# A change to a kernel

A Trainium2 kernel in raw Bass. Each change is traced through the code before it is run; then its result is given, and at the end why.

## The inputs

From the reference program:

~~~python
kernel_name = 'mk_flamingo_gated_d1_seqx_r4_1e13eb'
~~~

The reference program's inputs, by name, type and shape:

~~~text
x: float32 [2, 1024, 256]
ctx_1024: float32 [2, 77, 256]
g_xattn: float32 [1]
g_ffn: float32 [1]
L0_xattn_Wq: float32 [256, 512]
L0_xattn_Wk: float32 [256, 512]
L0_xattn_Wv: float32 [256, 512]
L0_xattn_Wo: float32 [512, 256]
L0_xattn_bo: float32 [256]
L0_ffn_w1: float32 [1024, 256]
L0_ffn_b1: float32 [1024]
L0_ffn_w2: float32 [256, 1024]
L0_ffn_b2: float32 [256]
~~~

## The kernel

This version passes the check below. Parts that the changes do not touch are left out, as marked.

~~~python
from contextlib import ExitStack
import concourse.bass as bass
from concourse import mybir
ALU = mybir.AluOpType
ACT = mybir.ActivationFunctionType
AX = mybir.AxisListType
F32 = mybir.dt.float32
BF16 = mybir.dt.bfloat16
F32R = mybir.dt.float32r
I8 = mybir.dt.int8
P = 128
B, N, D = 2, 1024, 256
M = 77
H, HD = 8, 64
INNER = H * HD
F = 1024
DK = D // P
PAIRS = H // 2
HALF = H // 2 * M
HM = H * M
MP = 2 * M
MW = 80
HMP = H * MW
MC = HMP // P
FC = F // P
TB = N // P
TILES = B * TB
TP = TILES // 2
SCALE = float(HD) ** -0.5
EPS = 1e-5
AQ, WQ = 16.0, 64.0
WARM = 6
FIRST_OF = tuple(range(0, TILES, 2))
BIAS_IN = {TILES - 5: (TILES - 9, TILES - 8), TILES - 4: (TILES - 7, TILES - 6), TILES - 3: (TILES - 5, TILES - 4),
           TILES - 2: (TILES - 3,), TILES - 1: (TILES - 2,)}
K_LAST = TILES - 4
HEAD0 = 1
WIN = 32
FLANK = WIN // 2
WINDOWS = HMP // 2 // WIN
EVEN = ((0, 0), (1, 0), (2, 0), (3, 1)), ((4, 1), (5, 2), (2, 1), (7, 2)), ((8, 3), (9, 3), (6, 2), (7, 3))
ODD = ((2, 0), (3, 1), (0, 0), (1, 0)), ((2, 1), (7, 2), (4, 1), (5, 2)), ((6, 2), (7, 3), (8, 3), (9, 3))
assert HEAD0 + M <= MW and HMP % P == 0 and 2 * MW == 5 * WIN and P == 4 * WIN
PARTS = ((0, 0), (0, 1), (1, 0))
def flamingo_kernel(nc, x, ctx_in, g_xattn, g_ffn, wq, wk, wv, wo, bo, w1, b1, w2, b2, out):
    x_v = x.rearrange("b (p t) d -> p b t d", p=P)
    out_v = out.rearrange("b (p t) d -> p b t d", p=P)
    with ExitStack() as stack:
        def sb(name, shape, dt=F32):
            return stack.enter_context(nc.sbuf_tensor(name, shape, dt))
        def ps(name, shape):
            return stack.enter_context(nc.psum_tensor(name, shape, F32))
        def sem(name):
            return stack.enter_context(nc.semaphore(name))
        x_sb = sb("x_sb", [P, TILES, D])
        ctx_sb = sb("ctx_sb", [M, B, D])
        wq_sb = sb("wq_sb", [P, DK, INNER])
        wk_sb = sb("wk_sb", [P, DK, INNER])
        wv_sb = sb("wv_sb", [P, DK, INNER])
        wo_sb = sb("wo_sb", [P, PAIRS, D])
# ... lines 61 to 80 left out
        w1T = sb("w1T", [P, DK, F], BF16)
        w2T = sb("w2T", [P, FC, D], BF16)
        b1q = sb("b1q", [P, FC], I8)
        b1z = sb("b1z", [P, FC])
        b2q = sb("b2q", [P, D], I8)
        b2_gated = sb("b2_gated", [P, D])
        tg = sb("tg", [P, 2])
        st1 = sb("st1", [P, TILES, 6])
        mv1 = sb("mv1", [P, TILES, 2])
        ve1 = sb("ve1", [P, TILES])
        rstd1 = sb("rstd1", [P, TILES])
        xn = sb("xn", [P, 2, D])
        xT = sb("xT", [P, 2, 2, DK, P], F32R)
        mx = sb("mx", [P, 2, H])
        probs = sb("probs", [P, 2, HMP])
        den = sb("den", [P, 2, H])
        rden = sb("rden", [P, 2, H])
        pT = sb("pT", [P, 2, 2, HMP], F32R)
        st2 = sb("st2", [P, 2, 6])
        mv2 = sb("mv2", [P, 2, 2])
        ve2 = sb("ve2", [P, 2, 1])
        rstd2 = sb("rstd2", [P, 2, 1])
        nm2 = sb("nm2", [P, 2, 1])
        yq = sb("yq", [P, 2, D], I8)
        x2T = sb("x2T", [P, TP, DK, 2, P], BF16)
        hid_q = sb("hid_q", [P, 4, 512], I8)
        hid = sb("hid", [P, TP, FC, 2, P], BF16)
        sc_ps = ps("sc_ps", [P, 2, 512])
        tr_ps = ps("tr_ps", [P, 1024])
        h_ps = ps("h_ps", [P, 2, 512])
        of_ps = ps("of_ps", [P, 2, 512])
        pT_ps = tr_ps[:, 0:HMP]
        xT_ps = tr_ps[:, HMP:HMP + D]
        attn_ps = of_ps[:, 0, 0:D]
        yT_ps = of_ps[:, 0, D:D + P // 2]
        ffn_ps = of_ps[:, 1, 0:D]
        wT_ps = of_ps[:, 1, :]
        tr_banks = tr_ps[:, :].rearrange("p (a m) -> p a m", a=2)
        sc_v = sc_ps[:, :, 0:HALF].rearrange("p a (h m) -> p a h m", m=M)
        yT_last = {T: sc_ps[:, T % 2, 0:P // 2] for T in range(TILES - 4, TILES)}
        ffn_last = {TILES - 5: of_ps[:, 0, 0:D], TILES - 4: tr_ps[:, 0:D], TILES - 3: tr_ps[:, 512:512 + D],
                    TILES - 2: sc_ps[:, 0, 0:D], TILES - 1: sc_ps[:, 1, 0:D]}
        def yT_of(T):
            return yT_last[T] if T in yT_last else yT_ps
        def ffn_of(T):
            return ffn_last[T] if T in ffn_last else ffn_ps
        def values_of(j):
            return vz[:, :, 2 * j:2 * j + 2, FLANK + HEAD0:FLANK + HEAD0 + M].rearrange("p b c m -> p c b m")
        def probs_v(T):
            return probs[:, T % 2, :].rearrange("p (h m) -> p h m", m=MW)[:, :, HEAD0:HEAD0 + M]
        k_banks = tr_banks, sc_ps
        q_banks = of_ps[:, 0, 0:D], of_ps[:, 1, 0:D], h_ps[:, 0, 0:D], h_ps[:, 1, 0:D]
        v_banks = of_ps[:, 1, 0:2 * MP], tr_ps[:, 0:2 * MP]
        def values_psum(j):
            return v_banks[j].rearrange("p (c b m) -> p c b m", c=2, b=B)
        a_banks = {(0, 0): of_ps, (1, 0): sc_ps, (0, 1): tr_banks, (1, 1): h_ps}
        def a_psum_of(c, half, b):
            return a_banks[c, half][:, :, 0:2 * MP].rearrange("p q (j b m) -> p q j b m", j=2, b=B)[:, :, :, b, :]
        def a_part(a, half):
            return a.rearrange("p (q j m) -> p q j m", q=2, m=M)[:, :, 2 * half:2 * half + 2, :]
        a_units = ((0, 0), (1, 0), (0, 1), (1, 1))
        def u_of(b, n, part):
            first, end = ((0, 2), (3, 5), (2, 3))[n]
            return u_sb[:, part, MC * b + first:MC * b + end, :].rearrange("p c n -> p (c n)")
        u_banks = {(0, 0): h_ps[:, 0, :], (0, 1): h_ps[:, 1, :], (0, 2): ffn_ps,
                   (1, 0): h_ps[:, 0, :], (1, 1): h_ps[:, 1, :], (1, 2): ffn_ps}
# ... lines 147 to 153 left out
            "zeroed", "ident_set", "consts", "vz_zero", "pad_set"))
        ctxT_psum, ctxT_ready = sem("ctxT_psum"), sem("ctxT_ready")
        k_psum, k01_ready, k23_ready = sem("k_psum"), sem("k01_ready"), sem("k23_ready")
        wqT_psum, wqT_even, wqT_odd = sem("wqT_psum"), sem("wqT_even"), sem("wqT_odd")
        a_psum, a_high, a_ready = sem("a_psum"), sem("a_high"), sem("a_ready")
        a1_copied, a1_high, a1_low = sem("a1_copied"), sem("a1_high"), sem("a1_low")
        u_copied, u_low_pool = sem("u_copied"), sem("u_low_pool")
        v_psum, v01_ready, v23_ready = sem("v_psum"), sem("v01_ready"), sem("v23_ready")
        u_psum, u_high, u_ready = sem("u_psum"), sem("u_high"), sem("u_ready")
        tg_ready, bo_high, bo_low, bo_rows = sem("tg_ready"), sem("bo_high"), sem("bo_low"), sem("bo_rows")
        w1_rounded, w2_rounded, wT_psum, w1T_ready, w2T_ready = (sem(n) for n in (
            "w1_rounded", "w2_rounded", "wT_psum", "w1T_ready", "w2T_ready"))
        b1_step, b1_ready, b2_step, b2_ready = sem("b1_step"), sem("b1_ready"), sem("b2_step"), sem("b2_ready")
        st1_done, mv1_ready, ve1_ready, rstd1_ready = (sem(n) for n in (
            "st1_done", "mv1_ready", "ve1_ready", "rstd1_ready"))
        xn_first, xn_ready, xT_psum, xT_high, xT_ready = sem("xn_first"), sem("xn_ready"), sem("xT_psum"), sem("xT_high"), sem("xT_ready")
        scores_ready, max_ready, centered, exp_done = sem("scores_ready"), sem("max_ready"), sem("centered"), sem("exp_done")
        den_ready, rden_ready, probs_ready = sem("den_ready"), sem("rden_ready"), sem("probs_ready")
        pT_psum, pT_high, pT_low = sem("pT_psum"), sem("pT_high"), sem("pT_low")
        attn_psum, x1_ready = sem("attn_psum"), sem("x1_ready")
        st2_done, mv2_ready, ve2_ready, rstd2_ready = (sem(n) for n in (
            "st2_done", "mv2_ready", "ve2_ready", "rstd2_ready"))
        ve2_dve = sem("ve2_dve")
        yq_ready, yT_psum, x2T_ready = sem("yq_ready"), sem("yT_psum"), sem("x2T_ready")
        hid_psum, hid_rounded, hid_ready = sem("hid_psum"), sem("hid_rounded"), sem("hid_ready")
        hid_rounded_dve, hid_ready_dve = sem("hid_rounded_dve"), sem("hid_ready_dve")
        bias_added = sem("bias_added")
        ffn_psum, result_ready, stored = sem("ffn_psum"), sem("result_ready"), sem("stored")
        block = stack.enter_context(nc.Block())
        def live(T):
            return 0 <= T < TILES
        @block.sync
        def _(sp):
            sp.dma_start(ctx_sb[:, 0, :], ctx_in[0, :, :]).then_inc(ctx_in_sb, 16)
            sp.dma_start(wk_sb[:, 0, :], wk[0:P, :]).then_inc(wk_in[0], 16)
            sp.dma_start(wq_sb[:, :, :], wq.rearrange("(c p) n -> p c n", p=P)).then_inc(wq_in, 16)
            sp.dma_start(x_sb[:, 0:2, :], x_v[:, 0, 0:2, :]).then_inc(x_in[0], 16)
            sp.dma_start(wv_sb[:, :, :], wv.rearrange("(c p) n -> p c n", p=P)).then_inc(wv_in, 16)
            sp.dma_start(x_sb[:, 2:4, :], x_v[:, 0, 2:4, :]).then_inc(x_in[1], 16)
            sp.dma_start(x_sb[:, 4:6, :], x_v[:, 0, 4:6, :]).then_inc(x_in[2], 16)
            sp.dma_start(wo_sb[:, :, :], wo.rearrange("(c p) n -> p c n", p=P)).then_inc(wo_in, 16)
            sp.dma_start(bo_sb[:, :], bo.rearrange("(a n) -> a n", a=1)).then_inc(bo_in, 16)
            sp.dma_start(g_sb[:, 0:1], g_xattn.rearrange("(a n) -> a n", a=1).to_broadcast([P, 1])).then_inc(g_in, 16)
            sp.dma_start(g_sb[:, 1:2], g_ffn.rearrange("(a n) -> a n", a=1).to_broadcast([P, 1])).then_inc(g_in, 16)
            sp.dma_start(w1_sb[:, :, :].rearrange("p (q e) d -> p q e d", e=2),
                         w1.rearrange("(q p e) d -> p q e d", p=P, e=2)).then_inc(w1_in, 16)
            sp.dma_start(x_sb[:, 6:8, :], x_v[:, 0, 6:8, :]).then_inc(x_in[3], 16)
            sp.dma_start(b1_sb[:, :].rearrange("p (q e) -> p q e", e=2),
                         b1.rearrange("(q p e) -> p q e", p=P, e=2)).then_inc(b1_in, 16)
            sp.dma_start(b2_sb[:, :], b2.rearrange("(a n) -> a n", a=1).to_broadcast([P, D])).then_inc(b2_in, 16)
            sp.dma_start(x_sb[:, 8:16, :], x_v[:, 1, :, :]).then_inc(x_in[4], 16)
            sp.dma_start(w2_sb[:, :, :], w2.rearrange("(c p) n -> p c n", p=P)).then_inc(w2_in, 16)
            for p in range(TP - 1):
                b, t = 2 * p // TB, 2 * p % TB
                sp.wait_ge(result_ready, 2 * p + 2)
                sp.dma_start(out_v[:, b, t:t + 2, :], x_sb[:, 2 * p:2 * p + 2, :]).then_inc(stored, 16)
            for T in range(TILES - 2, TILES):
                sp.wait_ge(result_ready, T + 1)
                sp.dma_start(out_v[:, T // TB, T % TB, :], x_sb[:, T, :]).then_inc(stored, 16)
            sp.wait_ge(stored, 16 * (TP + 1))
        @block.gpsimd
        def _(pool):
            nc.gpsimd.memset(ident[:, :], 0.0).then_inc(zeroed, 1)
            pool.wait_ge(zeroed, 1)
            nc.gpsimd.affine_select(out=ident[:, :], in_=ident[:, :], compare_op=ALU.not_equal, fill=1.0, base=0,
                                    pattern=[[-1, P]], channel_multiplier=1).then_inc(ident_set, 1)
            pool.wait_ge(ident_set, 1)
            nc.gpsimd.tensor_copy(ident_b[:, :], ident[:, :]).then_inc(consts, 1)
            nc.gpsimd.memset(mhalf[:, :], -0.5).then_inc(consts, 1)
            def rstd_first(first, end):
                t = slice(first, end)
                pool.wait_ge(mv1_ready, end)
                if first == 0:
                    pool.wait_ge(consts, 2)
                nc.gpsimd.tensor_scalar(ve1[:, t], mv1[:, t, 1], EPS, 1.0, ALU.add, ALU.mult).then_inc(ve1_ready, 1)
                pool.wait_ge(ve1_ready, len([T for T in FIRST_OF if T <= first]))
                nc.gpsimd.tensor_tensor(rstd1[:, t], ve1[:, t], mhalf[:, 0:end - first], ALU.pow).then_inc(rstd1_ready, end - first)
            def softmax_scale(T):
                pool.wait_ge(rden_ready, T + 1)
                nc.gpsimd.tensor_tensor(probs_v(T), probs_v(T), rden[:, T % 2, :].unsqueeze(2).to_broadcast([P, H, M]),
                                        ALU.mult).then_inc(probs_ready, 1)
            def normalise_second(T):
                i = T % 2
                if T == TILES - 1:
                    pool.wait_ge(ve2_dve, 2)
                else:
                    pool.wait_ge(mv2_ready, T + 1)
                    variance_second(T)
                nc.gpsimd.tensor_tensor(rstd2[:, i, :], ve2[:, i, :], mhalf[:, 0:1], ALU.pow).then_inc(rstd2_ready, 1)
                if T + 2 == TILES - 1:
                    softmax_scale(T + 2)
                pool.wait_ge(rstd2_ready, T + 1)
                if T >= 2:
                    pool.wait_ge(yT_psum, T - 1)
                nc.gpsimd.tensor_scalar(yq[:, i, :], x_sb[:, T, :], nm2[:, i, 0:1], rstd2[:, i, 0:1],
                                        ALU.add, ALU.mult).then_inc(yq_ready, 1)
            def variance_second(T):
                i = T % 2
                nc.gpsimd.tensor_scalar(ve2[:, i, :], mv2[:, i, 1:2], EPS, 1.0 / (AQ * AQ), ALU.add, ALU.mult).then_inc(ve2_ready, 1)
                nc.gpsimd.tensor_scalar(nm2[:, i, :], mv2[:, i, 0:1], -1.0, 1.0, ALU.mult, ALU.mult).then_inc(ve2_ready, 1)
                pool.wait_ge(ve2_ready, 2 * T + 2)
            def a1_parts(c):
                pool.wait_ge(a1_copied, 3 + c)
                nc.gpsimd.tensor_copy(a_sb[:, 0, 1, c, :], a1_whole[:, c, :]).then_inc(a1_high, 1)
                pool.wait_ge(a1_high, c + 1)
                nc.gpsimd.tensor_tensor(a_sb[:, 1, 1, c, :], a1_whole[:, c, :], a_sb[:, 0, 1, c, :].bitcast(F32),
                                        ALU.subtract).then_inc(a1_low, 1)
            def u_low(b, n):
                pool.wait_ge(u_high, 3 * b + n + 1)
                pool.wait_ge(u_copied, 1 if b == 0 else 2 + n)
                nc.gpsimd.tensor_tensor(u_of(b, n, 1), u_whole[:, n, :], u_of(b, n, 0).bitcast(F32),
                                        ALU.subtract).then_inc(u_low_pool, 1)
            def bias_parts():
                pool.wait_ge(bo_in, 16)
                nc.gpsimd.tensor_copy(bo_parts[:, 0, :], bo_sb[:, :]).then_inc(bo_high, 1)
                pool.wait_ge(bo_high, 1)
                nc.gpsimd.tensor_tensor(bo_parts[:, 1, :], bo_sb[:, :], bo_parts[:, 0, :].bitcast(F32),
                                        ALU.subtract).then_inc(bo_low, 1)
            def bias_rows(b):
                if b == 0:
                    pool.wait_ge(bo_low, 1)
                    pool.wait_ge(u_ready, 1)
                else:
                    pool.wait_ge(u_low_pool, 2)
                nc.gpsimd.tensor_copy(u_sb[0:1, :, MC * b, :], bo_parts[:, :, :].bitcast(F32)).then_inc(bo_rows, 1)
            def hidden_widen(k, n):
                p, half = k // 2, k % 2
                pool.wait_ge(hid_rounded, 2 * k + 1 + n if k <= K_LAST else K_LAST + k + 2)
                c = 4 * half + 2 * n
                nc.gpsimd.tensor_copy(hid[:, p, c:c + 2, :, :].rearrange("p c i r -> p (c i r)"),
                                      hid_q[:, (2 * k + n) % 4, :]).then_inc(hid_ready, 1)
            def hidden_bias():
                pool.wait_ge(b1_in, 16)
                nc.gpsimd.tensor_scalar(b1q[:, :], b1_sb[:, :], WQ, 1.0, ALU.mult, ALU.mult).then_inc(b1_step, 1)
                pool.wait_ge(b1_step, 1)
                nc.gpsimd.tensor_scalar(b1z[:, :], b1q[:, :], AQ / WQ, 1.0, ALU.mult, ALU.mult).then_inc(b1_ready, 1)
            def output_bias():
                pool.wait_ge(b2_in, 16)
                nc.gpsimd.tensor_scalar(b2q[:, :], b2_sb[:, :], WQ, 1.0, ALU.mult, ALU.mult).then_inc(b2_step, 1)
                pool.wait_ge(b2_step, 1)
                pool.wait_ge(tg_ready, 1)
                nc.gpsimd.tensor_scalar(b2_gated[:, :], b2q[:, :], 1.0 / WQ, tg[:, 1:2], ALU.mult, ALU.mult).then_inc(b2_ready, 1)
            def add_bias(T):
                if T == 0:
                    pool.wait_ge(b2_ready, 1)
                pool.wait_ge(yq_ready, T + 1)
                nc.gpsimd.tensor_tensor(x_sb[:, T, :], x_sb[:, T, :], b2_gated[:, :], ALU.add).then_inc(bias_added, 1)
            rstd_first(0, 2)
            a1_parts(0)
            rstd_first(2, 4)
            bias_parts()
            softmax_scale(0)
            bias_rows(0)
            u_low(0, 1)
            hidden_bias()
            for s in range(TILES):
                if live(s - 1):
                    normalise_second(s - 1)
                if live(s + 2):
                    softmax_scale(s + 1)
                if s == 0:
                    a1_parts(1)
                if s % 2 == 1 and s < TILES - 4:
                    rstd_first(s + 3, s + 5)
                if s == 1:
                    output_bias()
                if s in (2, 3):
                    u_low(1, s - 2)
                if s == 6:
                    bias_rows(1)
                if s >= 4:
                    hidden_widen(s - 4, 0)
                    hidden_widen(s - 4, 1)
                for T in BIAS_IN.get(s, (s - 4,) if live(s - 4) else ()):
                    add_bias(T)
            normalise_second(TILES - 1)
            hidden_widen(K_LAST + 1, 0)
            add_bias(TILES - 1)
            hidden_widen(K_LAST + 2, 0)
            hidden_widen(K_LAST + 3, 0)
        @block.scalar
        def _(act):
            def xT_copy(T):
                act.wait_ge(xT_psum, T + 1)
                nc.scalar.copy(xT[:, T % 2, 0, :, :].rearrange("p c n -> p (c n)"), xT_ps).then_inc(xT_high, 1)
            def minus_centred(T):
                act.wait_ge(mv1_ready, T + 1)
                act.wait_ge(xT_psum, T - 1)
                nc.scalar.activation(xn[:, T % 2, :], x_sb[:, T, :], ACT.Identity, bias=mv1[:, T, 0:1],
                                     scale=-1.0).then_inc(xn_ready, 1)
            def exponentials(T):
                act.wait_ge(rstd1_ready, T + 1)
                act.wait_ge(centered, T + 1)
                nc.scalar.activation(probs_v(T), probs_v(T), ACT.Exp, scale=rstd1[:, T:T + 1]).then_inc(exp_done, 1)
            def a_copy(n):
                c, half = a_units[n]
                act.wait_ge(a_psum, n + 1)
                nc.scalar.copy(a_part(a_sb[:, 0, 0, c, :], half), a_psum_of(c, half, 0)).then_inc(a_high, 1)
            def a1_copy(n):
                c, half = a_units[n]
                act.wait_ge(a_psum, n + 1)
                if half == 1:
                    act.wait_ge(a_ready, n + 1)
                nc.scalar.copy(a_part(a1_whole[:, c, :], half), a_psum_of(c, half, 1)).then_inc(a1_copied, 1)
            def u_copy_whole(b, n):
                act.wait_ge(u_psum, 3 * b + n + 1)
                if (b, n) == (1, 1):
                    act.wait_ge(u_low_pool, 1)
                nc.scalar.copy(u_whole[:, n, :], u_banks[b, n]).then_inc(u_copied, 1)
            def u_copy(b, n):
                act.wait_ge(u_psum, 3 * b + n + 1)
                nc.scalar.copy(u_of(b, n, 0), u_banks[b, n]).then_inc(u_high, 1)
            def pT_copy(T):
                act.wait_ge(pT_psum, T + 1)
                nc.scalar.copy(pT[:, T % 2, 0, :], pT_ps).then_inc(pT_high, 1)
            def hidden_round(k, n):
                p, half = k // 2, k % 2
                act.wait_ge(hid_psum, 2 * k + n + 1)
                if k == K_LAST + 2:
                    act.wait_ge(hid_ready_dve, 1)
                elif k == K_LAST + 3:
                    act.wait_ge(hid_ready, 2 * K_LAST + 1)
                elif k >= 2:
                    act.wait_ge(hid_ready, 2 * k + n - 3)
                for c in range(2):
                    chunk = 4 * half + 2 * n + c
                    ins = nc.scalar.activation(hid_q[:, (2 * k + n) % 4, D * c:D * c + D], h_ps[:, n, D * c:D * c + D],
                                               ACT.Relu, bias=b1z[:, chunk:chunk + 1])
                ins.then_inc(hid_rounded, 1)
            def rowsT_second(T):
                act.wait_ge(yT_psum, T + 1)
                nc.scalar.copy(x2T[:, T // 2, :, T % 2, :],
                               yT_of(T).bitcast(I8).rearrange("p (r c) -> p c r", c=DK)).then_inc(x2T_ready, 1)
            def round_weights(w_in, w_sb, w_q, done):
                act.wait_ge(w_in, 16)
                src, dst = w_sb[:, :, :].rearrange("p a b -> p (a b)"), w_q[:, :, :].rearrange("p a b -> p (a b)")
                for h in range(2):
                    nc.scalar.activation(dst[:, 1024 * h:1024 * h + 1024], src[:, 1024 * h:1024 * h + 1024], ACT.Copy,
                                         scale=WQ).then_inc(done, 1)
            def w1T_copy():
                act.wait_ge(wT_psum, 1)
                src = wT_ps.bitcast(I8).rearrange("p (n c) -> p c n", c=DK)
                for c in range(DK):
                    nc.scalar.activation(w1T[:, c, :], src[:, c, :], ACT.Copy, scale=1 / WQ).then_inc(w1T_ready, 1)
            def w2T_copy():
                act.wait_ge(wT_psum, 2)
                src = wT_ps.bitcast(I8).rearrange("p (q n e) -> p e q n", q=4, e=2)
                dst = w2T[:, :, :].rearrange("p (q e) n -> p e q n", e=2)
                for e in range(2):
                    nc.scalar.activation(dst[:, e, :, :], src[:, e, :, :], ACT.Copy, scale=1 / (WQ * AQ)).then_inc(w2T_ready, 1)
            act.dma_start(ctx_sb[:, 1, :], ctx_in[1, :, :]).then_inc(ctx_in_sb, 16)
            act.dma_start(wk_sb[:, 1, :], wk[P:2 * P, :]).then_inc(wk_in[1], 16)
# ... lines 406 to 422 left out
            a1_copy(3)
            act.wait_ge(vz_zero, 1)
            act.wait_ge(v_psum, 1)
            nc.scalar.copy(values_of(0), values_psum(0)).then_inc(v01_ready, 1)
            minus_centred(2)
            minus_centred(3)
            act.wait_ge(v_psum, 2)
            nc.scalar.copy(values_of(1), values_psum(1)).then_inc(v23_ready, 1)
            xT_copy(2)
            exponentials(0)
            u_copy(0, 0)
            u_copy(0, 1)
            u_copy_whole(0, 1)
            u_copy(0, 2)
            minus_centred(4)
            act.wait_ge(g_in, 32)
            nc.scalar.activation(tg[:, :], g_sb[:, :], ACT.Tanh).then_inc(tg_ready, 1)
            for s in range(TILES):
                if live(s + 1):
                    exponentials(s + 1)
                pT_copy(s)
                if live(s + 3):
                    xT_copy(s + 3)
                if s in (3, 4):
                    rowsT_second(s - 2)
                if live(s + 4) and s > 0:
                    minus_centred(s + 4)
                if s in (2, 5):
                    rowsT_second(s - 2)
                if s == 0:
                    round_weights(w1_in, w1_sb, w1q, w1_rounded)
                if s == 1:
                    w1T_copy()
                if s == 4:
                    act.wait_ge(b1_ready, 1)
                if s >= 4:
                    hidden_round(s - 4, 0)
                if s >= 6:
                    rowsT_second(s - 2)
                if s >= 4:
                    hidden_round(s - 4, 1)
                if s == 2:
                    for n in range(2):
                        u_copy(1, n)
                        u_copy_whole(1, n)
                if s == 3:
                    u_copy(1, 2)
# ... lines 470 to 478 left out
            hidden_round(K_LAST + 3, 0)
        @block.vector
        def _(dve):
            nc.vector.memset(vz[:, :, :, :], 0.0).then_inc(vz_zero, 1)
            for i in range(2):
                pads = probs[:, i, :].rearrange("p (h m) -> p h m", m=MW)
                nc.vector.memset(pads[:, :, HEAD0 + M:MW], 0.0).then_inc(pad_set, 1)
                nc.vector.memset(pads[:, 1:H, 0:HEAD0], 0.0).then_inc(pad_set, 1)
                nc.vector.memset(pads[:, 0, 0:HEAD0], 1.0).then_inc(pad_set, 1)
            def stats_first(first, end):
                dve.wait_ge(x_in[min(first, TB) // 2], 16)
                for T in range(first, end):
                    nc.vector.bn_stats(st1[:, T, :], x_sb[:, T, :]).then_inc(st1_done, 1)
                for T in range(first, end):
                    dve.wait_ge(st1_done, T + 1)
                    nc.vector.bn_aggr(mv1[:, T, :], st1[:, T, :]).then_inc(mv1_ready, 1)
            def center(T):
                i = T % 2
                dve.wait_ge(scores_ready, T + 1)
                nc.vector.tensor_reduce(mx[:, i, :].rearrange("p (a h) -> p a h", a=2), sc_v, AX.X,
                                        ALU.max).then_inc(max_ready, 1)
                dve.wait_ge(max_ready, T + 1)
                if T >= 2:
                    dve.wait_ge(pT_psum, T - 1)
                nc.vector.tensor_tensor(probs_v(T).rearrange("p (a h) m -> p a h m", a=2), sc_v,
                                        mx[:, i, :].rearrange("p (a h) -> p a h", a=2).unsqueeze(3)
                                        .to_broadcast([P, 2, H // 2, M]), ALU.subtract).then_inc(centered, 1)
            def denominators(T):
                i = T % 2
                dve.wait_ge(exp_done, T + 1)
                nc.vector.tensor_reduce(den[:, i, :], probs_v(T), AX.X,
                                        ALU.add).then_inc(den_ready, 1)
                dve.wait_ge(den_ready, T + 1)
                nc.vector.reciprocal(rden[:, i, :], den[:, i, :]).then_inc(rden_ready, 1)
            def a_low(n):
                c, half = a_units[n]
                dve.wait_ge(a_high, n + 1)
                if half == 0:
                    dve.wait_ge(a1_copied, n + 1)
                nc.vector.tensor_tensor(a_part(a_sb[:, 1, 0, c, :], half), a_psum_of(c, half, 0),
                                        a_part(a_sb[:, 0, 0, c, :], half).bitcast(F32), ALU.subtract).then_inc(a_ready, 1)
            def u_low(b, n):
                dve.wait_ge(u_high, 3 * b + n + 1)
                nc.vector.tensor_tensor(u_of(b, n, 1), u_banks[b, n], u_of(b, n, 0).bitcast(F32), ALU.subtract).then_inc(u_ready, 1)
            def rowsT_low(T):
                i = T % 2
                dve.wait_ge(xT_high, T + 1)
                nc.vector.tensor_tensor(xT[:, i, 1, :, :].rearrange("p c n -> p (c n)"), xT_ps,
                                        xT[:, i, 0, :, :].rearrange("p c n -> p (c n)").bitcast(F32),
                                        ALU.subtract).then_inc(xT_ready, 1)
            def probsT_low(T):
                dve.wait_ge(pT_high, T + 1)
                if live(T + 3):
                    dve.wait_ge(xT_high, T + 4)
                nc.vector.tensor_tensor(pT[:, T % 2, 1, :], pT_ps, pT[:, T % 2, 0, :].bitcast(F32),
                                        ALU.subtract).then_inc(pT_low, 1)
            def residual(T):
                dve.wait_ge(attn_psum, T + 1)
                nc.vector.scalar_tensor_tensor(out=x_sb[:, T, :], in0=attn_ps, scalar=tg[:, 0:1], in1=x_sb[:, T, :],
                                               op0=ALU.mult, op1=ALU.add).then_inc(x1_ready, 1)
            def stats_second(T):
                dve.wait_ge(x1_ready, T + 1)
                nc.vector.bn_stats(st2[:, T % 2, :], x_sb[:, T, :]).then_inc(st2_done, 1)
                dve.wait_ge(st2_done, T + 1)
                nc.vector.bn_aggr(mv2[:, T % 2, :], st2[:, T % 2, :]).then_inc(mv2_ready, 1)
            def result(T):
                dve.wait_ge(bias_added, T + 1)
                dve.wait_ge(ffn_psum, T + 1)
                nc.vector.scalar_tensor_tensor(out=x_sb[:, T, :], in0=ffn_of(T), scalar=tg[:, 1:2], in1=x_sb[:, T, :],
                                               op0=ALU.mult, op1=ALU.add).then_inc(result_ready, 1)
            def hidden_round(k):
                dve.wait_ge(hid_psum, 2 * k + 2)
                if k == K_LAST + 1:
                    dve.wait_ge(hid_ready, 2 * K_LAST)
                else:
                    dve.wait_ge(hid_ready_dve, k - K_LAST)
                for c in range(2):
                    chunk = 4 * (k % 2) + 2 + c
                    ins = nc.vector.tensor_scalar(hid_q[:, (2 * k + 1) % 4, D * c:D * c + D], h_ps[:, 1, D * c:D * c + D],
                                                  b1z[:, chunk:chunk + 1], 0.0, ALU.add, ALU.max)
                ins.then_inc(hid_rounded_dve, 1)
            def hidden_widen(k, n):
                if k == K_LAST:
                    dve.wait_ge(hid_rounded, 2 * k + n + 1)
                else:
                    dve.wait_ge(hid_rounded_dve, k - K_LAST)
                c = 4 * (k % 2) + 2 * n
                nc.vector.tensor_copy(hid[:, k // 2, c:c + 2, :, :].rearrange("p c i r -> p (c i r)"),
                                      hid_q[:, (2 * k + n) % 4, :]).then_inc(hid_ready_dve, 1)
            for j in range(1, PAIRS, 2):
                dve.wait_ge(wqT_psum, j + 1)
                nc.vector.tensor_scalar(wqT[:, j, :], q_banks[j], -SCALE, 1.0, ALU.mult, ALU.mult).then_inc(wqT_odd, 1)
            dve.wait_ge(k_psum, 2)
            nc.vector.tensor_copy(kT[:, 2:4, :], k_banks[1][:, :, 0:MP]).then_inc(k23_ready, 1)
            stats_first(0, 2)
            for T in range(2):
                dve.wait_ge(mv1_ready, T + 1)
                nc.vector.tensor_scalar(xn[:, T, :], x_sb[:, T, :], mv1[:, T, 0:1], -1.0, ALU.subtract,
                                        ALU.mult).then_inc(xn_first, 1)
            for n in range(len(a_units)):
                a_low(n)
            dve.wait_ge(xT_high, 2)
            nc.vector.tensor_tensor(xT[:, :, 1, :, :].rearrange("p i c n -> p i (c n)"),
                                    of_ps[:, 0, :].rearrange("p (i n) -> p i n", i=2),
                                    xT[:, :, 0, :, :].rearrange("p i c n -> p i (c n)").bitcast(F32),
                                    ALU.subtract).then_inc(xT_ready, 2)
            stats_first(2, 4)
            center(0)
            rowsT_low(2)
            stats_first(4, 5)
            denominators(0)
            u_low(0, 0)
            center(1)
            u_low(0, 2)
            stats_first(5, 6)
            dve.wait_ge(tg_ready, 1)
            for s in range(TILES):
                if live(s - 1):
                    residual(s - 1)
                    stats_second(s - 1)
                if live(s + 1):
                    denominators(s + 1)
                probsT_low(s)
                if live(s + 3):
                    rowsT_low(s + 3)
                if s == 4:
                    u_low(1, 2)
                if live(s - 6):
                    result(s - 6)
                if 1 <= s and live(s + 5):
                    stats_first(s + 5, s + 6)
                if live(s + 2):
                    center(s + 2)
            residual(TILES - 1)
            stats_second(TILES - 1)
            last = (TILES - 1) % 2
            dve.wait_ge(mv2_ready, TILES)
            nc.vector.tensor_scalar(ve2[:, last, :], mv2[:, last, 1:2], EPS, 1.0 / (AQ * AQ), ALU.add, ALU.mult).then_inc(ve2_dve, 1)
            nc.vector.tensor_scalar(nm2[:, last, :], mv2[:, last, 0:1], -1.0, 1.0, ALU.mult, ALU.mult).then_inc(ve2_dve, 1)
            hidden_widen(K_LAST, 0)
            result(TILES - 6)
            hidden_widen(K_LAST, 1)
            hidden_round(K_LAST + 1)
            hidden_widen(K_LAST + 1, 1)
            result(TILES - 5)
            hidden_round(K_LAST + 2)
            hidden_widen(K_LAST + 2, 1)
            result(TILES - 4)
            hidden_round(K_LAST + 3)
            hidden_widen(K_LAST + 3, 1)
            for T in range(TILES - 3, TILES):
                result(T)
        @block.tensor
        def _(pe):
            def warm_up(cols):
                nc.tensor.matmul(of_ps[:, 1, 0:cols], nc.const_aps.tensor(1.0, [P, P], BF16),
                                 nc.const_aps.tensor(1.0, [P, cols], BF16), start=True, stop=True)
            def keysT(w, done, pairs, bank):
                for j in pairs:
                    at = MP * (j % 2)
                    for c in range(DK):
                        ins = nc.tensor.matmul(bank[:, at:at + MP], w[:, c, P * j:P * j + P], ctxT[:, c, :],
                                               start=(c == 0), stop=(c == DK - 1))
                ins.then_inc(done, 1)
            def keys(c, pairs):
                for j in pairs:
                    ins = nc.tensor.matmul(k_banks[j // 2][:, j % 2, 0:MP], wk_sb[:, c, P * j:P * j + P], ctxT[:, c, :],
                                           start=(c == 0), stop=(c == DK - 1))
                if c == DK - 1:
                    ins.then_inc(k_psum, 1)
            def score_weights(c, half):
                for j in range(2 * half, 2 * half + 2):
                    for q in range(2):
                        rows, at = slice(HD * q, HD * q + HD), MP * (j % 2)
                        ins = nc.tensor.matmul(a_banks[c, half][:, q, at:at + MP], wqT[rows, j, P * c:P * c + P],
                                               kT[rows, j, :], start=True, stop=True, tile_position=(HD * q, 0))
                ins.then_inc(a_psum, 1)
            def output_window(b, q, w, j):
                rows, at = slice(HD * q, HD * q + HD), FLANK + WIN * w - MW * j
                chunk, row = (WINDOWS * q + w) // 4, WIN * ((WINDOWS * q + w) % 4)
                bank, col = ((0, 0), (0, D), (2, 0), (1, 0), (1, D))[chunk]
                two = w % 5 == 2
                return nc.tensor.matmul(u_banks[b, bank][row:row + WIN, col:col + D], vz[rows, b, j, at:at + WIN],
                                        wo_sb[rows, j, :], start=not two or j % 2 == 0, stop=not two or j % 2 == 1,
                                        tile_position=(HD * q, row))
            def output_weights(b):
                for r in range(3):
                    if (b, r) == (0, 1):
                        pe.wait_ge(v23_ready, 1)
                    for i in range(4):
                        even = output_window(b, 0, *EVEN[r][i])
                        odd = output_window(b, 1, *ODD[r][i])
                even.then_inc(u_psum, 1)
                odd.then_inc(u_psum, 2)
            def probsT_read(T):
                pe.wait_ge(pT_low, T + 1)
            def rowsT(T):
                pe.wait_ge(xn_ready, T - 1)
                pe.wait_ge(xT_ready, T)
                if T >= 4:
                    probsT_read(T - 4)
                for c in range(DK):
                    ins = nc.tensor.transpose(xT_ps[:, P * c:P * c + P], xn[:, T % 2, P * c:P * c + P], ident[:, :])
                ins.then_inc(xT_psum, 1)
            def scores(T):
# ... lines 684 to 689 left out
                for p, q in PARTS:
                    if q == 1 and T == 0:
                        pe.wait_ge(a_ready, len(a_units))
                    if p == 1:
                        pe.wait_ge(xT_ready, T + 1)
# ... lines 695 to 700 left out
            def probsT(T):
                pe.wait_ge(probs_ready, T + 1)
                if T > 0:
                    probsT_read(T - 1)
                else:
                    pe.wait_ge(pad_set, 6)
                pe.wait_ge(xT_ready, min(T + 3, TILES))
                for c in range(MC):
                    ins = nc.tensor.transpose(pT_ps[:, P * c:P * c + P], probs[:, T % 2, P * c:P * c + P], ident[:, :])
                ins.then_inc(pT_psum, 1)
            def attend(T):
                pe.wait_ge(pT_high, T + 1)
                if T > 0:
                    pe.wait_ge(x1_ready, T)
                if 1 < T < TILES - 2:
                    pe.wait_ge(x2T_ready, T - 1)
# ... lines 717 to 723 left out
                for p, q in PARTS:
                    if p == 1:
                        pe.wait_ge(pT_low, T + 1)
                    if T == 0 and q == 1:
                        pe.wait_ge(u_ready, 2)
                        pe.wait_ge(u_low_pool, 1)
                    for c in range(MC):
                        first, last = (c, p, q) == (0, *PARTS[0]), (c, p, q) == (MC - 1, *PARTS[-1])
                        ins = nc.tensor.matmul(attn_ps, pT[:, T % 2, p, P * c:P * c + P], u_sb[:, q, MC * (T // TB) + c, :],
                                               start=first, stop=last)
                ins.then_inc(attn_psum, 1)
            def quantisedT(T):
                pe.wait_ge(yq_ready, T + 1)
                if T not in yT_last:
                    pe.wait_ge(x1_ready, T + 2)
                else:
                    pe.wait_ge(centered, TILES)
                    if T - 2 in yT_last:
                        pe.wait_ge(x2T_ready, T - 1)
                ins = nc.tensor.transpose(yT_of(T).bitcast(BF16), yq[:, T % 2, :].bitcast(BF16), ident_b[:, :])
                ins.then_inc(yT_psum, 1)
            def hidden(k):
# ... lines 746 to 751 left out
                for n in range(2):
                    if k > K_LAST + 1:
                        pe.wait_ge(*((hid_rounded, K_LAST + k + 1) if n == 0 else (hid_rounded_dve, k - K_LAST - 1)))
                    elif k > 0:
                        pe.wait_ge(hid_rounded, 2 * k + n - 1)
                    for c in range(2):
# ... lines 758 to 763 left out
            def ffn_half(T, half):
                p, i = T // 2, T % 2
                k = 2 * p + half
                if k < K_LAST:
                    pe.wait_ge(hid_ready, 2 * k + 2)
                else:
                    pe.wait_ge(hid_ready_dve, k - K_LAST + 2)
                if k > K_LAST:
# ... lines 772 to 776 left out
            def ffn_out(T):
                if T == 0:
                    pe.wait_ge(w2T_ready, 2)
                elif T not in ffn_last:
                    pe.wait_ge(result_ready, T)
                ffn_half(T, 0)
                ffn_half(T, 1)
            def weights1T():
                pe.wait_ge(w1_rounded, 2)
                pe.wait_ge(u_ready, 2)
                pe.wait_ge(consts, 1)
                for n in range(FC):
                    ins = nc.tensor.transpose(wT_ps.bitcast(BF16)[:, P * n:P * n + P], w1q[:, n, :].bitcast(BF16), ident_b[:, :])
                ins.then_inc(wT_psum, 1)
            def weights2T():
                pe.wait_ge(w2_rounded, 2)
                pe.wait_ge(u_ready, 3)
                for q in range(4):
                    for o in range(DK):
                        n = DK * q + o
                        ins = nc.tensor.transpose(wT_ps.bitcast(BF16)[:, P * n:P * n + P],
                                                  w2q[:, o, D * q:D * q + D].bitcast(BF16), ident_b[:, :])
                ins.then_inc(wT_psum, 1)
# ... lines 800 to 837 left out
            keysT(wv_sb, v_psum, (0, 1), v_banks[0])
            pe.wait_ge(a_high, len(a_units))
            pe.wait_ge(a_ready, 2)
            pe.wait_ge(a1_copied, 2)
# ... lines 842 to 850 left out
            for s in range(TILES):
                if live(s + 3):
                    rowsT(s + 3)
                probsT(s)
# ... lines 855 to 865 left out
                if s >= 6:
                    ffn_out(s - 6)
                if live(s + 2):
                    scores(s + 2)
                attend(s)
            hidden(K_LAST)
            quantisedT(TILES - 2)
            ffn_out(TILES - 6)
            pe.wait_ge(x1_ready, TILES)
            ffn_half(TILES - 5, 0)
            hidden(K_LAST + 1)
# ... lines 877 to 886 left out
_INS = ['x', 'ctx_1024', 'g_xattn', 'g_ffn', 'L0_xattn_Wq', 'L0_xattn_Wk', 'L0_xattn_Wv', 'L0_xattn_Wo', 'L0_xattn_bo',
        'L0_ffn_w1', 'L0_ffn_b1', 'L0_ffn_w2', 'L0_ffn_b2']
_OUTS = [((2, 1024, 256), 'float32')]
def kernel(**inputs):
# ... lines 891 to 896 left out
    for name in _INS:
        a = _np.ascontiguousarray(inputs[name])
        arrays[f"in_{name}_dram"] = a
        args.append(nc.dram_tensor(f"in_{name}_dram", a.shape, _mybir.dt.from_np(a.dtype), kind="ExternalInput").ap())
    for i, (shape, dtype) in enumerate(_OUTS):
        dt = _mybir.dt.from_np(_np.dtype(dtype))
        args.append(nc.dram_tensor(f"out_{i}_dram", shape, dt, kind="ExternalOutput").ap())
    flamingo_kernel(nc, *args)
    r = _run(nc, [arrays], core_ids=[0])
    got = tuple(r.results[0][f"out_{i}_dram"] for i in range(len(_OUTS)))
    return got[0]
~~~

## The check

Each version is built for the chip and then run in the instruction-level simulator with its race detector on. The run must end, and the outputs must be finite and agree with the reference within bounds. A version can fail by a data race, a semaphore race, a deadlock, NaN or inf, wrong values, a read of memory that it has not written, or a refusal by the build. The simulator fills memory that was never written with NaN and refuses most reads of bytes that still belong to an earlier tile.

## Change 1, to the kernel above

~~~diff
--- before.py
+++ after.py
@@ -34,6 +34,7 @@
 BIAS_IN = {TILES - 5: (TILES - 9, TILES - 8), TILES - 4: (TILES - 7, TILES - 6), TILES - 3: (TILES - 5, TILES - 4),
            TILES - 2: (TILES - 3,), TILES - 1: (TILES - 2,)}
 K_LAST = TILES - 4
+ACT_STATS = range(3, TILES - 1)
 HEAD0 = 1
 WIN = 32
 FLANK = WIN // 2
@@ -101,6 +102,9 @@
         ve2 = sb("ve2", [P, 2, 1])
         rstd2 = sb("rstd2", [P, 2, 1])
         nm2 = sb("nm2", [P, 2, 1])
+        sum2 = sb("sum2", [P, TILES])
+        sq2 = sb("sq2", [P, TILES])
+        squares = sb("squares", [P, D])
         yq = sb("yq", [P, 2, D], I8)
         x2T = sb("x2T", [P, TP, DK, 2, P], BF16)
         hid_q = sb("hid_q", [P, 4, 512], I8)
@@ -174,6 +178,7 @@
         st2_done, mv2_ready, ve2_ready, rstd2_ready = (sem(n) for n in (
             "st2_done", "mv2_ready", "ve2_ready", "rstd2_ready"))
         ve2_dve = sem("ve2_dve")
+        nm2_ready, sq2_ready = sem("nm2_ready"), sem("sq2_ready")
         yq_ready, yT_psum, x2T_ready = sem("yq_ready"), sem("yT_psum"), sem("x2T_ready")
         hid_psum, hid_rounded, hid_ready = sem("hid_psum"), sem("hid_rounded"), sem("hid_ready")
         hid_rounded_dve, hid_ready_dve = sem("hid_rounded_dve"), sem("hid_ready_dve")
@@ -232,26 +237,33 @@
                 pool.wait_ge(rden_ready, T + 1)
                 nc.gpsimd.tensor_tensor(probs_v(T), probs_v(T), rden[:, T % 2, :].unsqueeze(2).to_broadcast([P, H, M]),
                                         ALU.mult).then_inc(probs_ready, 1)
+            def stats_on_act(T):
+                return len([t for t in ACT_STATS if t <= T])
+            def minus_mean_second(T):
+                pool.wait_ge(x1_ready, T + 1)
+                nc.gpsimd.tensor_scalar(nm2[:, T % 2, :], sum2[:, T:T + 1], -1.0 / D, 1.0, ALU.mult, ALU.mult).then_inc(nm2_ready, 1)
             def normalise_second(T):
                 i = T % 2
                 if T == TILES - 1:
                     pool.wait_ge(ve2_dve, 2)
+                elif T in ACT_STATS:
+                    pool.wait_ge(sq2_ready, stats_on_act(T))
+                    nc.gpsimd.tensor_scalar(ve2[:, i, :], sq2[:, T:T + 1], 1.0 / (D * AQ * AQ), EPS / (AQ * AQ), ALU.mult,
+                                            ALU.add).then_inc(ve2_ready, 1)
                 else:
                     pool.wait_ge(mv2_ready, T + 1)
-                    variance_second(T)
+                    nc.gpsimd.tensor_scalar(ve2[:, i, :], mv2[:, i, 1:2], EPS, 1.0 / (AQ * AQ), ALU.add, ALU.mult).then_inc(ve2_ready, 1)
+                    nc.gpsimd.tensor_scalar(nm2[:, i, :], mv2[:, i, 0:1], -1.0, 1.0, ALU.mult, ALU.mult).then_inc(nm2_ready, 1)
+                if T < TILES - 1:
+                    pool.wait_ge(ve2_ready, T + 1)
                 nc.gpsimd.tensor_tensor(rstd2[:, i, :], ve2[:, i, :], mhalf[:, 0:1], ALU.pow).then_inc(rstd2_ready, 1)
-                if T + 2 == TILES - 1:
-                    softmax_scale(T + 2)
                 pool.wait_ge(rstd2_ready, T + 1)
+                if T < TILES - 1:
+                    pool.wait_ge(nm2_ready, T + 1)
                 if T >= 2:
                     pool.wait_ge(yT_psum, T - 1)
                 nc.gpsimd.tensor_scalar(yq[:, i, :], x_sb[:, T, :], nm2[:, i, 0:1], rstd2[:, i, 0:1],
                                         ALU.add, ALU.mult).then_inc(yq_ready, 1)
-            def variance_second(T):
-                i = T % 2
-                nc.gpsimd.tensor_scalar(ve2[:, i, :], mv2[:, i, 1:2], EPS, 1.0 / (AQ * AQ), ALU.add, ALU.mult).then_inc(ve2_ready, 1)
-                nc.gpsimd.tensor_scalar(nm2[:, i, :], mv2[:, i, 0:1], -1.0, 1.0, ALU.mult, ALU.mult).then_inc(ve2_ready, 1)
-                pool.wait_ge(ve2_ready, 2 * T + 2)
             def a1_parts(c):
                 pool.wait_ge(a1_copied, 3 + c)
                 nc.gpsimd.tensor_copy(a_sb[:, 0, 1, c, :], a1_whole[:, c, :]).then_inc(a1_high, 1)
@@ -307,10 +319,16 @@
             u_low(0, 1)
             hidden_bias()
             for s in range(TILES):
-                if live(s - 1):
+                if live(s - 1) and s - 1 in ACT_STATS:
+                    minus_mean_second(s - 1)
+                    if live(s + 1):
+                        softmax_scale(s + 1)
                     normalise_second(s - 1)
-                if live(s + 2):
-                    softmax_scale(s + 1)
+                else:
+                    if live(s - 1):
+                        normalise_second(s - 1)
+                    if live(s + 1):
+                        softmax_scale(s + 1)
                 if s == 0:
                     a1_parts(1)
                 if s % 2 == 1 and s < TILES - 4:
@@ -341,6 +359,10 @@
                 act.wait_ge(xT_psum, T - 1)
                 nc.scalar.activation(xn[:, T % 2, :], x_sb[:, T, :], ACT.Identity, bias=mv1[:, T, 0:1],
                                      scale=-1.0).then_inc(xn_ready, 1)
+            def squares_second(T):
+                act.wait_ge(nm2_ready, T + 1)
+                nc.scalar.activation(squares[:, :], x_sb[:, T, :], ACT.Square, bias=nm2[:, T % 2, 0:1],
+                                     accum_out=sq2[:, T:T + 1]).then_inc(sq2_ready, 1)
             def exponentials(T):
                 act.wait_ge(rstd1_ready, T + 1)
                 act.wait_ge(centered, T + 1)
@@ -443,6 +465,8 @@
                 pT_copy(s)
                 if live(s + 3):
                     xT_copy(s + 3)
+                if s - 1 in ACT_STATS:
+                    squares_second(s - 1)
                 if s in (3, 4):
                     rowsT_second(s - 2)
                 if live(s + 4) and s > 0:
@@ -536,6 +560,10 @@
                 dve.wait_ge(attn_psum, T + 1)
                 nc.vector.scalar_tensor_tensor(out=x_sb[:, T, :], in0=attn_ps, scalar=tg[:, 0:1], in1=x_sb[:, T, :],
                                                op0=ALU.mult, op1=ALU.add).then_inc(x1_ready, 1)
+            def residual_summed(T):
+                dve.wait_ge(attn_psum, T + 1)
+                nc.vector.scalar_tensor_tensor(out=x_sb[:, T, :], in0=attn_ps, scalar=tg[:, 0:1], in1=x_sb[:, T, :],
+                                               op0=ALU.mult, op1=ALU.add, accum_out=sum2[:, T:T + 1]).then_inc(x1_ready, 1)
             def stats_second(T):
                 dve.wait_ge(x1_ready, T + 1)
                 nc.vector.bn_stats(st2[:, T % 2, :], x_sb[:, T, :]).then_inc(st2_done, 1)
@@ -593,7 +621,9 @@
             stats_first(5, 6)
             dve.wait_ge(tg_ready, 1)
             for s in range(TILES):
-                if live(s - 1):
+                if live(s - 1) and s - 1 in ACT_STATS:
+                    residual_summed(s - 1)
+                elif live(s - 1):
                     residual(s - 1)
                     stats_second(s - 1)
                 if live(s + 1):
@@ -612,7 +642,7 @@
             residual(TILES - 1)
             stats_second(TILES - 1)
             last = (TILES - 1) % 2
-            dve.wait_ge(mv2_ready, TILES)
+            dve.wait_ge(mv2_ready, TILES - len(ACT_STATS))
             nc.vector.tensor_scalar(ve2[:, last, :], mv2[:, last, 1:2], EPS, 1.0 / (AQ * AQ), ALU.add, ALU.mult).then_inc(ve2_dve, 1)
             nc.vector.tensor_scalar(nm2[:, last, :], mv2[:, last, 0:1], -1.0, 1.0, ALU.mult, ALU.mult).then_inc(ve2_dve, 1)
             hidden_widen(K_LAST, 0)
~~~

### Trace

1. Hunks in order.
- `ACT_STATS = range(3, TILES - 1)`: tiles 3 to 14, twelve tiles, since TILES = 2 * 8 = 16.
- New SBUF buffers `sum2` and `sq2` [P, 16] and `squares` [P, 256], all fp32.
- New semaphores `nm2_ready` and `sq2_ready`.
- GpSimd: `stats_on_act` and `minus_mean_second` are added; `normalise_second` is rewritten; `variance_second` and the inner `softmax_scale(T + 2)` are removed.
- GpSimd loop: `softmax_scale(s + 1)` moves between `minus_mean_second` and `normalise_second`.
- ScalarE: `squares_second` is added, and is called after `xT_copy(s + 3)`.
- VectorE: `residual_summed` with `accum_out=sum2` is added; the loop uses it for s - 1 in ACT_STATS and skips `stats_second` there.
- VectorE tail: the wait on `mv2_ready` goes from TILES to `TILES - len(ACT_STATS)`.

2. Growth in SBUF is 64 + 64 + 1024 bytes per partition, which is small.

3. Writers of the new buffers. `sum2[:, T:T + 1]` is written by `residual_summed(T)` with `.then_inc(x1_ready, 1)`, and read in `minus_mean_second(T)` after `pool.wait_ge(x1_ready, T + 1)`. `x1_ready` comes only from VectorE, once per tile, 16 in all, so value T + 1 means tile T. `sq2[:, T:T + 1]` is written by `squares_second(T)` and read after `pool.wait_ge(sq2_ready, stats_on_act(T))`: 1 for T = 3, 6 for T = 8, 12 for T = 14. Those counts match twelve increments from ScalarE. No column is read before it is written.

4. Count of `nm2_ready`. Tiles 0, 1, 2 increment it in the else branch of `normalise_second`, tiles 3 to 14 in `minus_mean_second`, all on GpSimd in tile order. The total is 15. `act.wait_ge(nm2_ready, T + 1)` asks for 4 at T = 3 and 15 at T = 14. The GpSimd wait is guarded by `if T < TILES - 1`, so tile 15 never asks for 16. This closes.

5. Count of `ve2_ready`. There is now one increment per tile for tiles 0 to 14, and `pool.wait_ge(ve2_ready, T + 1)` asks for 1 to 15. The old target 2T + 2 went away with `variance_second`. Tile 15 uses `ve2_dve` with 2, from two VectorE instructions. The counts agree.

6. Can `nm2[:, T % 2, :]` be overwritten while ScalarE reads it? `minus_mean_second(5)` writes slot 1, last read by `squares_second(3)` and by the GpSimd yq of tile 3. The squares read is finished, since `normalise_second(3)` waited for `sq2_ready` before going on. The yq read is an earlier instruction on the same engine, and before `minus_mean_second(5)` GpSimd waits in `normalise_second(4)` for `ve2_ready` 5, which a GpSimd instruction after that read posts.

7. `squares[:, :]` has one slot and no reader. Is `squares_second(4)` ordered behind `squares_second(3)`? It waits for `nm2_ready` 5, which GpSimd posts in `minus_mean_second(4)`, after the wait for `sq2_ready` 1 in `normalise_second(3)`. That chain orders the two writes.

8. x_sb. `squares_second(T)` reads x_sb[T] behind `nm2_ready`, which GpSimd posts only after `x1_ready`. `add_bias(T)` writes x_sb[T] after `yq_ready` T + 1, and yq follows `sq2_ready`. Both sides are ordered.

9. Does the new order on GpSimd close a cycle? At s = 4: `minus_mean_second(3)` needs `residual_summed(3)`, first on VectorE at s = 4. `softmax_scale(5)` needs `denominators(5)`, next on VectorE, and `exponentials(5)`, first on ScalarE at s = 4. `squares_second(3)` comes later on ScalarE and needs only nm2. `normalise_second(3)` needs that. Nothing there looks backwards. At s = 14, `softmax_scale(15)` runs once; at s = 15, `live(16)` is false. At s = 0 the else branch runs `softmax_scale(1)`. Tiles 1 to 15 each get one call. Parts of `attend`, `scores` and `hidden` are left out, but no changed wait lies in their printed lines.

10. Operands. `nm2` = -sum/256 and Square with bias nm2 gives (x - mean)². Summed and scaled by 1/(D·AQ²) plus EPS/AQ², this equals (var + EPS)/AQ², the same quantity as in the else branch. The Trainium skill, on ScalarE activation LUTs, lists Square as a function and gives ACTIVATE a pointer bias and an accumulator output. GpSimd touches only SBUF here. `residual_summed` has one PSUM tensor input, `attn_ps`, as before.

11. The counters of the removed calls. `stats_second` runs now for s - 1 = 0, 1, 2 in the loop and for `stats_second(TILES - 1)` in the tail: four calls in place of sixteen. `mv2_ready` therefore reaches 4. The tail wait became 16 - 12 = 4, and the GpSimd waits for tiles 0 to 2 ask for 1, 2, 3. That semaphore agrees.

12. The other counter in the same function is `st2_done`. The body still reads `nc.vector.bn_stats(st2[:, T % 2, :], x_sb[:, T, :]).then_inc(st2_done, 1)` and then `dve.wait_ge(st2_done, T + 1)`. The hunk at `residual_summed` shows this function as unchanged context. T = 0: value 1, wait 1. T = 1: 2 and 2. T = 2: 3 and 3. T = 15: bn_stats takes the value to 4, while the wait asks for 16.

13. Does anything else raise `st2_done`? The only printed increment is that bn_stats, and statistics for tiles 3 to 14 no longer use it. The first-statistics path uses `st1_done`. VectorE therefore stops in the tail with 4 < 16, before `bn_aggr` of tile 15.

14. What follows from that stop. VectorE does not reach `ve2_dve`, `hidden_widen(K_LAST, 0)` or `result(TILES - 6)`. GpSimd waits in `normalise_second(15)` for `ve2_dve` 2. `result` ran in the loop for tiles 0 to 9 only, so `result_ready` stays at 10, and sync waits for 12 at p = 5. No other engine can release VectorE.

15. Weighing. The accesses of steps 3 to 8 are ordered and the values of step 10 agree, so no earlier data race or wrong value shows. The wait for `st2_done` 16 against a maximum of 4 cannot be met on any schedule. The forecast is a hang in the VectorE tail.

Verdict before the run: it deadlocks (chance of passing: 2 in 100).

### Result

The version deadlocked.

~~~text
DeadlockException: Deadlock detected!
simulate(): machine quiescent with 11 timeline(s) still parked — deadlock:
  Core 0: DVE is stuck at I-1218 (BNStatsAggregate, kernel.py:571): st2_done (Sem178) is 4 and must be >= 16. Everything found on this core that adds to it has run; DVE I-1216 (BNStats, kernel.py:569) is the last in program order.
  Core 0: SP is stuck at I-80 (DMACopy, kernel.py:214): result_ready (Sem195) is 10 and must be >= 12. DVE I-1226 (TensorScalarPtr, kernel.py:575) would add 1, but comes 5 instructions after I-1218, where DVE is stuck; 5 more instructions would add to it.
  Core 0: ACT is stuck at I-817 (TensorCopy, kernel.py:407): yT_psum (Sem186) is 15 and must be >= 16. PE I-2490 (Matmult, kernel.py:773) would add 1, but comes 1 instruction after I-2489, where PE is stuck.
  Core 0: PL is stuck at I-423 (TensorTensor, kernel.py:259): ve2_dve (Sem182) is 0 and must be >= 2. DVE I-1220 (TensorScalarPtr, kernel.py:646) would add 1, but comes 1 instruction after I-1218, where DVE is stuck; 1 more instruction woul
~~~

## Trying a fix

Step 12 of the trace found this: DVE's message, st2_done at 4 and needing 16, is its wait `T + 1` for T = 15. The parked SP, ACT and PL follow from it. The wait must omit the twelve tiles of `ACT_STATS`, as the `mv2_ready` wait does.

~~~diff
--- before.py
+++ after.py
@@ -568,5 +568,5 @@
                 dve.wait_ge(x1_ready, T + 1)
                 nc.vector.bn_stats(st2[:, T % 2, :], x_sb[:, T, :]).then_inc(st2_done, 1)
-                dve.wait_ge(st2_done, T + 1)
+                dve.wait_ge(st2_done, T + 1 - len([t for t in ACT_STATS if t < T]))
                 nc.vector.bn_aggr(mv2[:, T % 2, :], st2[:, T % 2, :]).then_inc(mv2_ready, 1)
             def result(T):
~~~

The waits become 1, 2, 3 and 4, each met by the bn_stats just before it. The tail then runs for the first time: VectorE overwrites slot 1 of `ve2` and `nm2`, last read for tile 13. Its wait for `attn_psum` 16 likely follows `yq_ready` 14 through `quantisedT(13)` in left-out lines of the tensor loop, and yq follows the squares. That left-out order is the main risk, with the accuracy of the new sums. Chance of passing: 90 in 100.

The patched version passed the check.

The run confirms the recounted wait and ends with outputs within bounds, though it was not made on a chip. The patch cures the fault: each wait asks for the `bn_stats` issued so far, so no order is added and nothing of the change is given up. The forecast's path through `quantisedT(13)` guessed at left-out lines. The run met no race there, but does not show which lines give the order.

## Why change 1 failed

The deciding rule is that a wait above the sum of all increments is never met. Before the change `stats_second` ran for every tile in order, so the tile number plus one was also the count of `bn_stats` issued. A chip would hang too; the Trainium skill's page on debugging hangs names an unsatisfiable semaphore wait as a usual cause. The chip was not run.

The trace in hindsight. Steps 12 and 13 decided it, and step 14's account of the other engines holds.

Of `stats_second`, the hunk that step 12 names shows only the first three lines. The wait that decides the case stands below them, in no hunk, which is how the change left it as it was.

Step 11's 4 for `mv2_ready` is the count in the code. In the failing run it stays at 3, because the fourth `bn_aggr` is the instruction where VectorE is stuck.

Step 6 looks only at GpSimd's writes of `nm2`. VectorE's tail also writes slot 1, for tile 15; the last readers of that slot before it are `squares_second(13)` and the yq of tile 13. The failing run stopped before that write; the patched version made it and passed.

That version changes only the one wait, so its pass also settles for the simulator the order in steps 6 to 8 and the accumulator operands in step 10. The unprinted lines that step 9 left aside do not bear on the finding.

To carry over. When a change makes a function run for only some tiles, recount every semaphore that its body increments against every wait on it, the waits inside the body included, at every tile that still calls it.
